# A change to a kernel

A Trainium2 kernel in raw Bass. Each change is traced through the code before it is run; then its result is given, and at the end why.

## The inputs

From the reference program:

~~~python
kernel_name = 'mk_early_fusion_embed_d1_tok_img1024_r4_1e73f5'
~~~

The reference program's inputs, by name, type and shape:

~~~text
x: float32 [8, 64, 256, 4]
x_txt: int32 [8, 128]
L0_tok_Wq_w: float32 [64, 64]
L0_tok_Wq_b: float32 [64]
L0_tok_Wk_w: float32 [64, 64]
L0_tok_Wk_b: float32 [64]
L0_tok_Wv_w: float32 [64, 64]
L0_tok_Wv_b: float32 [64]
L0_tok_w_bias: float32 [256, 256]
L0_tok_out_w: float32 [256, 256]
L0_tok_out_b: float32 [256]
L0_tok_ln_g: float32 [256]
L0_tok_ln_b: float32 [256]
L0_tok_local_mask: bool [256, 256]
L0_txt_emb: float32 [8000, 256]
L0_txt_Wq: float32 [4, 256, 256]
L0_txt_Wk: float32 [4, 256, 256]
L0_txt_Wv: float32 [4, 256, 256]
L0_txt_Wc: float32 [4, 256, 256]
L0_txt_W1: float32 [4, 256, 1024]
L0_txt_b1: float32 [4, 1024]
L0_txt_W2: float32 [4, 1024, 256]
L0_txt_b2: float32 [4, 256]
L0_txt_g1: float32 [4, 256]
L0_txt_be1: float32 [4, 256]
L0_txt_g2: float32 [4, 256]
L0_txt_be2: float32 [4, 256]
L0_attn_attention_mask: int32 [4, 1024]
L0_attn_Wq: float32 [256, 256]
L0_attn_bq: float32 [256]
L0_attn_Wqa: float32 [256, 256]
L0_attn_bqa: float32 [256]
L0_attn_Wk: float32 [256, 256]
L0_attn_bk: float32 [256]
L0_attn_Wka: float32 [256, 256]
L0_attn_bka: float32 [256]
L0_attn_Wv: float32 [256, 256]
L0_attn_bv: float32 [256]
L0_attn_gamma: float32 [256]
L0_attn_beta: float32 [256]
L0_ffn_w_g: float32 [256, 8]
L0_ffn_c_fc: float32 [8, 256, 1024]
L0_ffn_c_proj: float32 [8, 1024, 256]
~~~

## The kernel

This version passes the check below. Parts that the changes do not touch are left out, as marked.

~~~python
import concourse.bass as bass
from concourse import mybir
from contextlib import ExitStack
F32 = mybir.dt.float32
I32 = mybir.dt.int32
U32 = mybir.dt.uint32
U8 = mybir.dt.uint8
BF16 = mybir.dt.bfloat16
F32R = mybir.dt.float32r
ACT = mybir.ActivationFunctionType
ALU = mybir.AluOpType
AX = mybir.AxisListType
P = 128
B, F, L_TOK, HT = 8, 64, 256, 4
D = 256
DC = D // P
L_TXT = 128
VOCAB, H, KD, M, LAYERS = 8000, 16, 16, 1024, 4
MC = M // P
TPB = (L_TOK + L_TXT) // P
NT = B * TPB
E, TOPK = 8, 2
N = NT * P
# ... lines 24 to 26 left out
CT = 120
CTN = CAP // CT
HALF = CAP // 2
EPS = 1e-5
START = 64
# ... lines 32 to 49 left out
def program(nc, a, out):
    with ExitStack() as ctx:
        def sb(name, shape, dt=F32):
            return ctx.enter_context(nc.sbuf_tensor(name, shape, dt))
# ... lines 54 to 65 left out
        ps = ctx.enter_context(nc.psum_tensor("banks", [P, 8, 512], F32))
# ... lines 67 to 69 left out
        s["acc"] = nc.dram_tensor("mixed_rows", [N + P, D], F32, kind="Internal").ap()
# ... lines 71 to 134 left out
def load_text_layer(sp, s, lay, p):
# ... lines 136 to 138 left out
    for i, n in enumerate(("Wq", "Wk", "Wv")):
        sp.dma_start(w["qkv"][:, :, i, :], at(n)[bass.ds(lay, 1)].rearrange("o (c p) n -> p (o c) n", p=P)).then_inc(done, 16)
    sp.dma_start(w["wc"][:], at("Wc")[bass.ds(lay, 1)].rearrange("o (c p) n -> p (o c) n", p=P)).then_inc(done, 16)
    sp.dma_start(w["w1"][:], at("W1")[bass.ds(lay, 1)].rearrange("o (c p) n -> p (o c) n", p=P)).then_inc(done, 16)
    sp.dma_start(w["w2"][:], at("W2")[bass.ds(lay, 1)].rearrange("o (c p) n -> p (o c) n", p=P)).then_inc(done, 16)
    for i, n in enumerate(("b2", "g1", "be1", "g2", "be2")):
        sp.dma_start(w["vec"][:, i, :], at(n)[bass.ds(lay, 1), :].to_broadcast([P, D])).then_inc(done, 16)
    sp.dma_start(w["b1"][:], at("b1")[bass.ds(lay, 1), :].rearrange("o (c p) -> p (o c)", p=P), allow_slow_non_contiguous=True).then_inc(done, 16)
# ... lines 147 to 157 left out
def load_expert(sp, s, e):
    a, g, WS = s["a"], s["expert_phase"], s["expert_w"]["WS"]
    sp.dma_start(WS[:, 0, :].rearrange("p (c n) -> p c n", c=DC), a["L0_ffn_c_fc"][bass.ds(e, 1)].rearrange("o (c p) n -> p (o c) n", p=P)).then_inc(g["ew_loaded0"], 16)
    sp.dma_start(WS[:, 1, :].rearrange("p (c n) -> p c n", c=MC), a["L0_ffn_c_proj"][bass.ds(e, 1)].rearrange("o (c p) n -> p (o c) n", p=P)).then_inc(g["ew_loaded1"], 16)
def tok_phase(s, made):
# ... lines 163 to 169 left out
    nc, a, K, ident, Hs, ps, sb = s["nc"], s["a"], s["K"], s["ident"], s["Hs"], s["ps"], s["sb"]
    wraw = sb("tok_wraw", [F, 3, F])
    WT = sb("tok_wt", [F + 1, HT, 4 * F])
# ... lines 173 to 193 left out
    with blk:
        @blk.sync
        def _(sp):
# ... lines 197 to 202 left out
            for i, n in enumerate(("L0_tok_Wq_b", "L0_tok_Wk_b", "L0_tok_Wv_b")):
                sp.dma_start(WT[F:F + 1, :, i * F:(i + 1) * F], a[n].rearrange("(o h n) -> o h n", o=1, h=1).to_broadcast([1, HT, F])).then_inc(g["tb_load"], 16)
            sp.dma_start(WT[F:F + 1, :, 3 * F:], a["L0_tok_out_b"].rearrange("(o h n) -> o h n", o=1, n=F)).then_inc(g["tb_load"], 16)
# ... lines 206 to 215 left out
        def _(pool):
# ... lines 217 to 219 left out
            for b in range(B):
                pool.indirect_dma_start(out=Hs[:, b * TPB + 2, :], out_offset=None, in_=a["L0_txt_emb"],
                                        in_offset=bass.IndirectOffsetOnAxis(ap=ids[:, b:b + 1], axis=0)).then_inc(txt["sw_emb"], 16)
# ... lines 223 to 226 left out
        def _(pe):
            def project(t, lt):
# ... lines 229 to 232 left out
                for h in range(HT):
                    last = nc.tensor.matmul(ps[:, 2 * lt + h // 2, (h % 2) * 256:(h % 2) * 256 + 256],
                                            xv[:, h, lt * P:(lt + 1) * P], WT[:, h, :], start=True, stop=True)
# ... lines 236 to 248 left out
            def out_project(t, tt):
                pe.wait_ge(g["yt_done"], START + 2 * t + tt + 1)
                pe.wait_ge(g["tz_scaled"], START + 2 * t + tt)
                for c in range(DC):
                    last = nc.tensor.matmul(ps[:, 7, 0:D], YT[:, tt, c, :], ow[:, c, :], start=(c == 0), stop=(c == DC - 1))
                last.then_inc(g["o_done"], 1)
# ... lines 255 to 270 left out
            for t in range(B):
# ... lines 272 to 276 left out
                out_project(t, 0)
                if t + 1 < B:
                    mix(t + 1, 0)
                out_project(t, 1)
# ... lines 281 to 283 left out
        def _(act):
            def exps(t, lt):
                u = t % 2
                if lt == 0:
                    act.wait_ge(g["mix_done"], START + 2 * t - 2)
                    act.wait_ge(g["tz_scaled"], START + 2 * t - 2)
                act.wait_ge(g["proj_done"], START + 2 * t + lt + 1)
                v = ps[:, 2 * lt:2 * lt + 2, :].rearrange("p b (h f) -> p (b h) f", f=256)
                nc.scalar.activation(EK[:, u, lt, D:2 * D].rearrange("p (h f) -> p h f", f=F), v[:, :, F:2 * F], ACT.Exp)
                nc.scalar.activation(EQ[:, u, lt, :].rearrange("p (h f) -> p h f", f=F), v[:, :, 0:F], ACT.Exp, scale=-1.0)
                nc.scalar.activation(XR[:, u, lt, :].rearrange("p (h f) -> p h f", f=F), v[:, :, 3 * F:4 * F], ACT.Copy).then_inc(g["tokact_done"], 1)
# ... lines 295 to 302 left out
            for lt in range(2):
                exps(0, lt)
            for t in range(B):
                if t + 1 < B:
                    exps(t + 1, 0)
                    exps(t + 1, 1)
# ... lines 309 to 311 left out
        def _(dve):
            ch = Chain(dve, g["tok_chain"])
            ch.begin(0)
            def weigh(t, lt):
# ... lines 316 to 318 left out
                nc.vector.tensor_tensor(out=EK[:, u, lt, 0:D].rearrange("p (h f) -> p h f", f=F), in0=v[:, :, 2 * F:3 * F],
                                        in1=EK[:, u, lt, D:2 * D].rearrange("p (h f) -> p h f", f=F), op=ALU.mult).then_inc(g["ekv_done"], 1)
            def gate(t, tt):
                dve.wait_ge(g["mix_done"], START + 2 * t + tt + 1)
                dve.wait_ge(g["yt_tr"], START + 2 * t + tt - 1)
                ch.link(nc.vector.scalar_tensor_tensor(out=DEN[:, tt, :], in0=EQ[:, t % 2, tt, :], scalar=1.0, in1=ps[:, 4 + tt, D:2 * D], op0=ALU.add, op1=ALU.mult))
                ch.link(nc.vector.reciprocal(DEN[:, tt, :], DEN[:, tt, :]))
                nc.vector.tensor_tensor(out=Y[:, tt, :], in0=ps[:, 4 + tt, 0:D], in1=DEN[:, tt, :], op=ALU.mult).then_inc(g["y_done"], 1)
            def residual(t, tt):
                u = t % 2
                dve.wait_ge(g["o_done"], START + 2 * t + tt + 1)
                nc.vector.tensor_tensor(out=Z[:, u, tt, :], in0=ps[:, 7, 0:D], in1=XR[:, u, tt, :], op=ALU.add).then_inc(g["tz_scaled"], 1)
# ... lines 331 to 334 left out
                if tt == 1:
                    nc.vector.tensor_scalar(out=VE[:, u, :], in0=MV[:, u, :, 1], scalar1=EPS, scalar2=None, op0=ALU.add).then_inc(g["tvar_done"], 1)
            def norm(t, tt):
# ... lines 338 to 342 left out
                ch.link(nc.vector.tensor_scalar(out=z, in0=z, scalar1=MV[:, u, tt, 0:1], scalar2=RS[:, u, tt:tt + 1], op0=ALU.subtract, op1=ALU.mult))
                ch.link(nc.vector.tensor_tensor(out=z, in0=z, in1=gb[:, 0, :], op=ALU.mult))
                nc.vector.tensor_tensor(out=Hst(Hs, t * TPB + tt), in0=z, in1=gb[:, 1, :], op=ALU.add).then_inc(g["tok_out"], 1)
            dve.wait_ge(g["tm_load"], START + 32)
            nc.vector.tensor_tensor(out=wb[:], in0=wb[:], in1=msk[:].bitcast(U8), op=ALU.mult).then_inc(g["tw_mask"], 1)
            dve.wait_ge(s["consts_loaded"], 16)
            dve.wait_ge(g["tw_tr"], START + 1)
            for h in range(HT):
                nc.vector.tensor_copy(WT[0:F, h, 0:3 * F], ps[0:F, 0, 0:3 * F]).then_inc(g["tw_ready"], 1)
            nc.vector.tensor_copy(WT[0:F, :, 3 * F:], ident[0:F, None, 0:F].to_broadcast([F, HT, F])).then_inc(g["tw_ready"], 1)
# ... lines 353 to 359 left out
            ic.link(nc.vector.tensor_scalar(out=idn[:], in0=idf[:], scalar1=0.0, scalar2=float(VOCAB), op0=ALU.is_lt, op1=ALU.mult))
            ic.link(nc.vector.tensor_tensor(out=idf[:], in0=idf[:], in1=idn[:], op=ALU.add))
# ... lines 362 to 377 left out
def txt_phase(s, made):
    sem = s["sem"]
    if made is None:
        names = ["ids_loaded", "ids_chain", "ids_ready", "sw_emb", "emb_ready", "w_loaded0", "w_loaded1", "aids_ready", "ones_set",
                 "h_tr", "ht_done", "qk_mm", "q_done", "q2_done", "k_done", "k2_done", "v_mm", "v_done", "s_mm", "shift_done", "shift_tr", "shiftT_done", "strips_mm",
                 "st_mm", "exp_done", "pv_mm", "heads_read", "heads_done", "wc_mm", "z1_done", "var1_done", "rstd1_done", "h1_done", "h1b_done",
                 "h1_tr", "h1t_done", "ff1_mm", "ff1_done", "ff2_mm", "z2_done", "var2_done", "rstd2_done", "txt_out",
# ... lines 385 to 387 left out
    nc, a, K, ident, Hs, ps, sb = s["nc"], s["a"], s["K"], s["ident"], s["Hs"], s["ps"], s["sb"]
    G = 4
    NS = 8
    STEPS = 2 * LAYERS
# ... lines 392 to 409 left out
    H1B = sb("h1_b2", [P, 2, G, D])
    h1T = sb("h1T", [P, DC, G * P])
    F1T = sb("ff1T", [P, MC, G * P])
    ST = sb("txt_st", [P, 2, G, 6])
    MV = sb("txt_mv", [P, 2, G, 2])
# ... lines 415 to 421 stand in the diff
        return W[(t // 2) % 2]
    def weights_in(eng, t):
        if t % 2 == 0:
            lay = t // 2
            eng.wait_ge(g[f"w_loaded{lay % 2}"], START + 192 * (lay // 2) + 192)
    blk = nc.Block()
    with blk:
# ... lines 429 to 435 left out
        def _(pool):
# ... lines 437 to 441 left out
            def add_b2(t, j):
# ... lines 443 to 445 left out
                nc.gpsimd.tensor_tensor(out=H1B[:, t % 2, j, :], in0=Z[:, j, :], in1=w_of(t)["vec"][:, 0, :], op=ALU.add).then_inc(g["h1b_done"], 1)
            def rstd2(t, j):
                if t < 0:
                    return
                pool.wait_ge(g["var2_done"], START + G * t + j + 1)
# ... lines 451 to 465 stand in the diff
            for j in range(G):
                rstd2(STEPS - 1, j)
        @blk.tensor
        def _(pe):
            def h_columns(t, j):
# ... lines 471 to 478 left out
            def v_rows(t, j):
# ... lines 480 to 483 left out
                for c in range(DC):
                    last = nc.tensor.matmul(ps[:, BV[j % 2], 0:D], hT[:, c, j * P:(j + 1) * P], w_of(t)["qkv"][:, c, 2, :], start=(c == 0), stop=(c == DC - 1))
                last.then_inc(g["v_mm"], 1)
            def k_columns(t, dc):
                if dc == 0:
                    pe.wait_ge(g["v_done"], START + G * t + G)
                    pe.wait_ge(g["ht_done"], START + G * t + G)
                    if t > 0:
                        pe.wait_ge(g["exp_done"], START + 2 * NS * t)
                for c in range(DC):
                    last = nc.tensor.matmul(ps[:, BB + dc, :], w_of(t)["qkv"][:, c, 1, dc * P:(dc + 1) * P], hT[:, c, :], start=(c == 0), stop=(c == DC - 1))
                last.then_inc(g["qk_mm"], 1)
            def q_columns(t, dc):
                for c in range(DC):
                    last = nc.tensor.matmul(ps[:, BD[dc], :], w_of(t)["qkv"][:, c, 0, dc * P:(dc + 1) * P], hT[:, c, :], start=(c == 0), stop=(c == DC - 1))
                last.then_inc(g["qk_mm"], 1)
            def score(t, sl, i):
                j, c, r = sl // 2, sl % 2, 32 * i
                return nc.tensor.matmul(ps[:, BA + i % 2, (i // 2) * 256:(i // 2 + 1) * 256], QT[r:r + 32, c, j * P:(j + 1) * P],
# ... lines 503 to 525 left out
            def shift_columns(t, sl):
                pe.wait_ge(g["shift_done"], START + NS * t + sl + 1)
                nc.tensor.transpose(ps[:, BA, 0:P // 2].bitcast(BF16), NMP[:].rearrange("p b r -> p (b r)"), identB[:]).then_inc(g["shift_tr"], 1)
            def slot(t, sl):
                n = NS * t + sl
                pe.wait_ge(g["shiftT_done"], START + n + 1)
                if sl < 2:
                    pe.wait_ge(g["q2_done"], START + 2 * t + sl + 1)
                if sl == 0:
                    pe.wait_ge(g["k2_done"], START + 2 * t + 2)
                    pe.wait_ge(g["k_done"], START + 2 * t + 2)
                else:
                    pe.wait_ge(g["exp_done"], START + 2 * n)
                for i in (0, 1):
                    score_by_key(t, sl, i)
                if sl + 1 < NS:
                    scores_upper(t, sl + 1)
                for i in (0, 1):
                    last = shift(t, sl, i)
                last.then_inc(g["strips_mm"], 1)
                if sl > 0:
                    values(t, sl - 1)
                pe.wait_ge(g["strips_mm"], START + n + t + 2)
                if sl + 1 < NS:
                    scores_lower(t, sl + 1)
                for i in (2, 3):
                    score_by_key(t, sl, i)
                for i in (2, 3):
                    shift(t, sl, i).then_inc(g["st_mm"], 1)
# ... lines 555 to 566 left out
            def out_project(t, j):
                pe.wait_ge(g["heads_done"], START + G * t + j + 1)
                pe.wait_ge(g["h1t_done"], START + G * t + j)
                for c in range(DC):
                    last = nc.tensor.matmul(ps[:, BE, 0:D], OT[:, c, :], w_of(t)["wc"][:, c, :], start=(c == 0), stop=(c == DC - 1))
                last.then_inc(g["wc_mm"], 1)
            def h1_columns(t, j):
                pe.wait_ge(g["h1_done"], START + G * t + j + 1)
                for c in range(DC):
                    last = nc.tensor.transpose(ps[:, BE, D + c * P:D + (c + 1) * P], Z[:, j, c * P:(c + 1) * P], ident)
                last.then_inc(g["h1_tr"], 1)
            def up(t, m):
                if t < 0:
                    return
                if m < 2:
                    pe.wait_ge(g["q2_done"], START + 2 * (t + 1) + m + 1 if t + 1 < STEPS else START + 2 * STEPS)
                if m == 0:
                    pe.wait_ge(g["h1t_done"], START + G * t + G)
                if m >= 2:
                    pe.wait_ge(g["ff1_done"], START + MC * t + m - 1)
                for c in range(DC):
                    last = nc.tensor.matmul(ps[:, BD[m % 2], :], w_of(t)["w1"][:, c, m * P:(m + 1) * P], h1T[:, c, :], start=(c == 0), stop=(c == DC - 1))
                last.then_inc(g["ff1_mm"], 1)
# ... lines 590 to 597 stand in the diff
                    last = nc.tensor.matmul(ps[:, BD[j % 2], 0:D], F1T[:, m, j * P:(j + 1) * P], w_of(t)["w2"][:, m, :], start=(m == 0), stop=(m == MC - 1))
                if part == 1:
                    last.then_inc(g["ff2_mm"], 1)
            pe.wait_ge(g["emb_ready"], START + 1)
            pe.wait_ge(g["aids_ready"], START + 1 + DC)
# ... lines 603 to 607 left out
            k_columns(0, 0)
            q_columns(0, 0)
            k_columns(0, 1)
            scores_upper(0, 0)
            q_columns(0, 1)
# ... lines 613 to 674 stand in the diff
                    scores_lower(t + 1, 0)
                h1_columns(t, 3)
            for m in range(MC):
                up(STEPS - 1, m)
            for j in range(G):
                down(STEPS - 1, j, 0)
                down(STEPS - 1, j, 1)
        @blk.scalar
        def _(act):
# ... lines 684 to 686 left out
            def v_out(t, j):
                act.wait_ge(g["v_mm"], START + G * t + j + 1)
                nc.scalar.activation(VA[:, t % 2, j, :, 0:KD], ps[:, BV[j % 2], 0:D].rearrange("p (h k) -> p h k", k=KD), ACT.Copy).then_inc(g["v_done"], 1)
# ... lines 690 to 696 left out
            def shift_out(t, sl):
                act.wait_ge(g["shift_tr"], START + NS * t + sl + 1)
                for e in range(2):
                    last = nc.scalar.activation(NMT[:, sl % 2, e, :], ps[:, BA, 0:P // 2].bitcast(BF16), ACT.Copy, scale=K[:, C_ME + e:C_ME + e + 1])
                last.then_inc(g["shiftT_done"], 1)
            def exps(t, sl):
                n = NS * t + sl
                for x in range(2):
                    act.wait_ge(g["st_mm"], START + 2 * n + x + 1)
                    nc.scalar.activation(PR[:, n % 2, x, :], ps[:, BB + x, :], ACT.Exp).then_inc(g["exp_done"], 1)
            def h1_out(t, j):
                act.wait_ge(g["h1_tr"], START + G * t + j + 1)
                nc.scalar.activation(h1T[:, :, j * P:(j + 1) * P], ps[:, BE, D:2 * D].rearrange("p (c l) -> p c l", c=DC), ACT.Copy).then_inc(g["h1t_done"], 1)
            def relu(t, m):
                if t < 0:
                    return
                act.wait_ge(g["ff1_mm"], START + MC * t + m + 1)
                nc.scalar.activation(F1T[:, m, :], ps[:, BD[m % 2], :], ACT.Relu, bias=w_of(t)["b1"][:, m:m + 1]).then_inc(g["ff1_done"], 1)
# ... lines 715 to 718 left out
            for dc in range(DC):
                q_out(0, dc)
            for dc in range(DC):
                q_masked(0, dc)
            for t in range(STEPS):
# ... lines 724 to 744 stand in the diff
                shift_out(t, 5)
                h1_out(t, 0)
# ... lines 747 to 760 stand in the diff
                    v_out(t + 1, 2)
                    v_out(t + 1, 3)
                h1_out(t, 2)
                if more:
                    q_out(t + 1, 0)
                    q_masked(t + 1, 0)
                    q_out(t + 1, 1)
                h1_out(t, 3)
                if more:
                    q_masked(t + 1, 1)
            for m in range(MC):
                relu(STEPS - 1, m)
        @blk.vector
        def _(dve):
# ... lines 775 to 780 left out
            nc.vector.tensor_tensor(out=hv, in0=hv, in1=K[:, None, C_PE:C_PE + D].to_broadcast([P, B, D]), op=ALU.add).then_inc(g["emb_ready"], 1)
            ch = Chain(dve, g["txt_chain"])
            ch.begin(0)
            def k_out(t, dc):
                dve.wait_ge(g["qk_mm"], START + 4 * t + 2 * dc + 1)
                kt = ps[:, BB + dc, :].rearrange("p (g l) -> p g l", g=G)
                for e in range(2):
                    last = nc.vector.tensor_scalar(out=K2[:, dc, :, e, :], in0=kt, scalar1=K[:, C_EO + e:C_EO + e + 1], scalar2=None, op0=ALU.mult)
# ... lines 789 to 791 left out
            def row_max(t, sl):
                c = sl % 2
                dve.wait_ge(g["s_mm"], START + NS * t + sl + 1)
                ch.link(nc.vector.tensor_reduce(out=NM[:], in_=ps[:, BA:BA + 2, :].rearrange("p b (i l) -> p (b i) l", i=4), op=ALU.max, axis=AX.X, negate=True))
# ... lines 796 to 799 left out
            def heads_out(t, j):
                dve.wait_ge(g["pv_mm"], START + NS * t + 2 * j + 2)
                nc.vector.transpose(T1[:].rearrange("p a l -> p (a l)"), ps[:, BC, :]).then_inc(g["heads_read"], 1)
                dve.wait_ge(g["heads_read"], START + G * t + j + 1)
                ch.link(nc.vector.reciprocal(RC[:], T1[:, :, KD]))
                ch.link(nc.vector.tensor_tensor(out=T2[:], in0=T1[:, :, 0:KD], in1=RC[:, :, None].to_broadcast([P, 16, KD]), op=ALU.mult))
                dve.wait_ge(g["wc_mm"], START + G * t + j)
                nc.vector.transpose(OT[:].rearrange("p c l -> p (c l)"), T2[:].rearrange("p a k -> p (a k)")).then_inc(g["heads_done"], 1)
            def stats(z, i, j, t, count):
# ... lines 809 to 811 left out
                nc.vector.tensor_scalar(out=VE[:, i, j:j + 1], in0=MV[:, i, j, 1:2], scalar1=EPS, scalar2=None, op0=ALU.add).then_inc(g[count], 1)
            def norm(z, i, j, ga, be, to, count):
                ch.link(nc.vector.tensor_scalar(out=z, in0=z, scalar1=MV[:, i, j, 0:1], scalar2=RS[:, i, j:j + 1], op0=ALU.subtract, op1=ALU.mult))
                ch.link(nc.vector.tensor_tensor(out=z, in0=z, in1=ga, op=ALU.mult))
                nc.vector.tensor_tensor(out=to, in0=z, in1=be, op=ALU.add).then_inc(g[count], 1)
            def residual1(t, j):
# ... lines 818 to 820 left out
                nc.vector.tensor_tensor(out=Z[:, j, :], in0=ps[:, BE, 0:D], in1=Hst(Hs, tile_of(t, j)), op=ALU.add).then_inc(g["z1_done"], 1)
# ... lines 822 to 826 left out
            def residual2(t, j):
                if t < 0:
                    return
                dve.wait_ge(g["ff2_mm"], START + G * t + j + 1)
                dve.wait_ge(g["h1b_done"], START + G * t + j + 1)
                z = H1B[:, t % 2, j, :]
                nc.vector.tensor_tensor(out=z, in0=ps[:, BD[j % 2], 0:D], in1=z, op=ALU.add).then_inc(g["z2_done"], 1)
                dve.wait_ge(g["z2_done"], START + G * t + j + 1)
                stats(z, 1, j, t, "var2_done")
            def norm2(t, j):
                if t < 0:
                    return
                dve.wait_ge(g["rstd2_done"], START + G * t + j + 1)
                norm(H1B[:, t % 2, j, :], 1, j, w_of(t)["vec"][:, 3, :], w_of(t)["vec"][:, 4, :], Hst(Hs, tile_of(t, j)), "txt_out")
# ... lines 841 to 844 left out
            k_plain(0, 1)
            for t in range(STEPS):
                u = t - 1
                weights_in(dve, t)
                row_max(t, 1)
# ... lines 850 to 876 stand in the diff
                residual1(t, 3)
                if more:
                    k_plain(t + 1, 0)
                norm1(t, 3)
                if more:
# ... lines 882 to 884 left out
            for j in range(G):
                residual2(STEPS - 1, j)
                if j:
                    norm2(STEPS - 1, j - 1)
            norm2(STEPS - 1, G - 1)
GROUPS = ((0, 1), (2, 3), (4, 5), (6,), (7,))
ROW = D + 4
C_TOK, C_IDX, C_W0, C_W1 = D, D + 1, D + 2, D + 3
def mid_phase(s, made):
# ... lines 894 to 903 left out
    nc, a, K, ident, Hs, ps, sb = s["nc"], s["a"], s["K"], s["ident"], s["Hs"], s["ps"], s["sb"]
# ... lines 905 to 963 left out
    SI = sb("scatter_at", [P, NT, TOPK], I32)
# ... lines 965 to 982 left out
    with blk:
        @blk.sync
        def _(sp):
# ... lines 986 to 990 left out
            sp.dma_start(s["acc"][N:N + P, :], Z0[:, 0, 0:D]).then_inc(g["acc_filled"], 16)
            for n in range(NT):
                sp.wait_ge(g["attn_out"], START + n + 1)
                sp.dma_start(s["acc"][n * P:(n + 1) * P, :], Hs[:, n, :]).then_inc(g["acc_filled"], 16)
            sp.wait_ge(g["acc_filled"], START + 16 * (NT + 1))
        @blk.gpsimd
        def _(pool):
# ... lines 998 to 1003 left out
            def scatter(i, k, tiles):
# ... lines 1005 to 1008 left out
                for n in tiles:
                    pool.indirect_dma_start(out=s["xd"], out_offset=bass.IndirectOffsetOnAxis(ap=SI[:, n, k:k + 1], axis=0),
# ... lines 1011 to 1276 left out
        def _(dve):
# ... lines 1278 to 1281 left out
            def stats1(b):
# ... lines 1283 to 1292 left out
                nc.vector.tensor_scalar(out=VE[:, u, :], in0=MV[:, u, :, 1], scalar1=1.0 + EPS, scalar2=EPS * EPS, op0=ALU.mult, op1=ALU.add).then_inc(g["avar_done"], 1)
            def shift1(b):
                u = b % 2
                dve.wait_ge(g["arstd_done"], START + b + 1)
                nc.vector.scalar_tensor_tensor(out=SH[:, u, :], in0=MV[:, u, :, 0], scalar=-1.0, in1=RS[:, u, :], op0=ALU.mult, op1=ALU.mult).then_inc(g["shift1_done"], 1)
            def row_max1(n):
# ... lines 1299 to 1301 left out
                nc.vector.tensor_reduce(out=NM[:, 0, j:j + 1], in_=ps[:, B_QA[n % 2], D:2 * D], op=ALU.max, axis=AX.X, negate=True).then_inc(g["max1_done"], 1)
            def weigh_q(n):
# ... lines 1304 to 1308 left out
                nc.vector.scalar_tensor_tensor(out=WQ[:, j, :], in0=E1[:, j, :], scalar=RC[:, 0, j:j + 1], in1=ps[:, B_QA[n % 2], 0:D], op0=ALU.mult, op1=ALU.mult).then_inc(g["wq_done"], 1)
            def mix(n):
# ... lines 1311 to 1313 left out
                nc.vector.tensor_tensor(out=Mx[:, j, :], in0=ps[:, sum_bank(n, 0), 0:D], in1=KV[:, b % 2, j, 0:D], op=ALU.mult).then_inc(g["m_done"], 1)
            def row_max2(n):
                j = n % TPB
                dve.wait_ge(g["klog_mm"], START + n + 1)
                nc.vector.tensor_reduce(out=NM[:, 1, j:j + 1], in_=ps[:, sum_bank(n, 1), 0:D], op=ALU.max, axis=AX.X, negate=True).then_inc(g["max2_done"], 1)
            def weigh_k(n):
# ... lines 1320 to 1322 left out
                nc.vector.scalar_tensor_tensor(out=KW[:, j, :], in0=E2[:, j, :], scalar=RC[:, 1, j:j + 1], in1=Mx[:, j, :], op0=ALU.mult, op1=ALU.mult).then_inc(g["kw_done"], 1)
            def add_out(n):
                b, j = n // TPB, n % TPB
                dve.wait_ge(g["cum2_mm"], START + n + 1)
                nc.vector.tensor_tensor(out=TM[:, j, :], in0=ps[:, sum_bank(n, 2), 0:D], in1=KV[:, b % 2, j, D:2 * D], op=ALU.mult).then_inc(g["tm_done"], 1)
            def add_rows(n):
                dve.wait_ge(g["tm_done"], START + n + 1)
                nc.vector.tensor_tensor(out=Hst(Hs, n), in0=TM[:, n % TPB, :], in1=Hst(Hs, n), op=ALU.add).then_inc(g["attn_out"], 1)
            def stats3(b):
# ... lines 1332 to 1341 left out
                nc.vector.tensor_scalar(out=VE3[:], in0=MV3[:, :, 1], scalar1=EPS, scalar2=None, op0=ALU.add).then_inc(g["var3_done"], 1)
            def shift3(b):
                dve.wait_ge(g["rstd3_done"], START + b + 1)
                nc.vector.scalar_tensor_tensor(out=SH3[:], in0=MV3[:, :, 0], scalar=-1.0, in1=RS3[:], op0=ALU.mult, op1=ALU.mult).then_inc(g["shift3_done"], 1)
            def picks(i):
# ... lines 1347 to 1351 left out
                for k in range(TOPK):
                    top = TP[:, k, 0:nt]
                    index = X3[:, t0:t0 + nt, C_IDX] if k == 0 else ix
                    ch.link(nc.vector.tensor_reduce(out=top, in_=lg, op=ALU.max, axis=AX.X))
                    ch.link(nc.vector.tensor_tensor(out=eq, in0=lg, in1=top[:, :, None].to_broadcast([P, nt, E]), op=ALU.is_equal))
                    ch.link(nc.vector.tensor_tensor(out=eq, in0=eq, in1=rev, op=ALU.mult))
                    ch.link(nc.vector.tensor_reduce(out=index, in_=eq, op=ALU.max, axis=AX.X))
                    ch.link(nc.vector.tensor_tensor(out=oh[:, :, k, :], in0=rev, in1=index[:, :, None].to_broadcast([P, nt, E]), op=ALU.is_equal))
                    if k == 0:
                        ch.link(nc.vector.tensor_scalar(out=eq, in0=oh[:, :, 0, :], scalar1=-1.0, scalar2=1.0, op0=ALU.mult, op1=ALU.add))
                        ch.link(nc.vector.tensor_tensor(out=lg, in0=lg, in1=eq, op=ALU.mult))
                        ch.link(nc.vector.scalar_tensor_tensor(out=lg, in0=oh[:, :, 0, :], scalar=-3e38, in1=lg, op0=ALU.mult, op1=ALU.add))
# ... lines 1364 to 1366 left out
                for j in range(nt):
                    ch.link(nc.vector.tensor_tensor(out=CUM[:, j + 1, :, :].rearrange("p k e -> p (k e)"), in0=CUM[:, j, :, :].rearrange("p k e -> p (k e)"),
                                                    in1=oh[:, j, :, :].rearrange("p k e -> p (k e)"), op=ALU.add))
# ... lines 1370 to 1372 left out
            def weights(i):
                nt, t0 = TPB * len(GROUPS[i]), tiles_before(i)
                dve.wait_ge(g["gap_exp"], START + i + 1)
                ch.link(nc.vector.tensor_scalar(out=W1P[:, 0:nt], in0=GAP[:, 0:nt], scalar1=1.0, scalar2=None, op0=ALU.add))
                ch.link(nc.vector.reciprocal(X3[:, t0:t0 + nt, C_W0], W1P[:, 0:nt]))
                ch.link(nc.vector.tensor_tensor(out=X3[:, t0:t0 + nt, C_W1], in0=X3[:, t0:t0 + nt, C_W0], in1=GAP[:, 0:nt], op=ALU.mult))
            def slots(i):
# ... lines 1380 to 1388 left out
                nc.vector.tensor_tensor(out=at[:, :, 0, :], in0=inc[:, :, 0, :], in1=base[:, None, 0:E].to_broadcast([P, nt, E]), op=ALU.add)
                nc.vector.tensor_tensor(out=at[:, :, 1, :], in0=base[:, None, E:2 * E].to_broadcast([P, nt, E]), in1=inc[:, :, 1, :], op=ALU.subtract)
                ch.link(nc.vector.tensor_tensor(out=rk[:, :, 1, :], in0=inc[:, :, 1, :], in1=TOT[:, None, :].to_broadcast([P, nt, E]), op=ALU.add))
                nc.vector.sem_inc(g["ranks_read"], 1)
                flat = lambda x: x.rearrange("p t k e -> p (t k e)")
                ch.link(nc.vector.scalar_tensor_tensor(out=flat(ko), in0=flat(rk), scalar=float(CAP), in1=flat(OH[:, 0:nt, :, :]), op0=ALU.is_lt, op1=ALU.mult))
                ch.link(nc.vector.tensor_tensor(out=flat(at), in0=flat(at), in1=flat(ko), op=ALU.mult))
                nc.vector.tensor_reduce(out=kept, in_=ko, op=ALU.add, axis=AX.X)
                ch.link(nc.vector.tensor_reduce(out=sl, in_=at, op=ALU.add, axis=AX.X))
                trash = K[:, C_TRASH + TOPK * t0:C_TRASH + TOPK * (t0 + nt)].rearrange("p (t k) -> p t k", k=TOPK)
                ch.link(nc.vector.scalar_tensor_tensor(out=kept, in0=kept, scalar=-1.0, in1=trash, op0=ALU.add, op1=ALU.mult))
# ... lines 1400 to 1408 left out
            for c in range(DC):
                nc.vector.tensor_scalar(out=BQR[:, c, :], in0=ones, scalar1=COL[:, 2, c:c + 1], scalar2=None, op0=ALU.mult).then_inc(g["aw_rep"], 1)
# ... lines 1411 to 1413 left out
            nc.vector.tensor_scalar(out=W[:, :, 1, :], in0=ps[:, 1, :].rearrange("p (c n) -> p c n", n=D), scalar1=SCALE, scalar2=None, op0=ALU.mult).then_inc(g["aw_ready"], 1)
            dve.wait_ge(g["fold_mm"], START + 2)
            ch.link(nc.vector.tensor_tensor(out=BI[:, 1, :], in0=ps[:, 2, 0:D], in1=BI[:, 1, :], op=ALU.add))
            nc.vector.tensor_scalar(out=BI[:, 1, :], in0=BI[:, 1, :], scalar1=SCALE, scalar2=None, op0=ALU.mult).then_inc(g["aw_ready"], 1)
            nc.vector.tensor_scalar(out=WKA[:], in0=WKA[:], scalar1=SCALE, scalar2=None, op0=ALU.mult).then_inc(g["aw_ready"], 1)
            nc.vector.tensor_scalar(out=BKA[:], in0=BKA[:], scalar1=SCALE, scalar2=None, op0=ALU.mult).then_inc(g["aw_ready"], 1)
# ... lines 1420 to 1426 left out
            ch.link(nc.vector.tensor_scalar(out=ROWS[:], in0=BP[:, 0, :], scalar1=ident[0:3, 0:1], scalar2=None, op0=ALU.mult))
            ch.link(nc.vector.scalar_tensor_tensor(out=ROWS[:], in0=BP[:, 1, :], scalar=ident[0:3, 1:2], in1=ROWS[:], op0=ALU.mult, op1=ALU.add))
            nc.vector.scalar_tensor_tensor(out=ROWS[:], in0=BP[:, 2, :], scalar=ident[0:3, 2:3], in1=ROWS[:], op0=ALU.mult, op1=ALU.add).then_inc(g["bias_rows"], 1)
            shift1(1)
            dve.wait_ge(g["zeros_set"], START + 1)
            nc.vector.tensor_copy(Z0[:, :, C_TOK].bitcast(I32), K[:, C_SPARE:C_SPARE + 15]).then_inc(g["zeros_set"], 1)
            nc.vector.tensor_copy(X3[:, :, C_TOK].bitcast(I32), K[:, C_ROWID:C_ROWID + NT])
            nc.vector.memset(CUM[:, 0, :, :], 0.0)
            ch.link(nc.vector.tensor_scalar(out=REV[:], in0=K[:, C_IOTA:C_IOTA + E], scalar1=-1.0, scalar2=float(E), op0=ALU.mult, op1=ALU.add))
# ... lines 1436 to 1477 left out
def expert_phase(s, made):
    sem = s["sem"]
    if made is None:
        names = ["ew_loaded0", "ew_loaded1", "xe_loaded0", "xe_loaded1", "xe_tr", "xt_hi", "xt_done", "fc_mm", "w_split0", "w_split1",
                 "fc_hi", "fc_lo", "pj_hi", "pj_lo", "gelu_done", "g_hi", "g_split", "down_mm", "meta_eq", "meta_done", "ye_done", "sw_added0", "sw_added1", "out_stored"]
        return {n: sem(n) for n in names}
    g = made
    nc, a, K, ident, Hs, ps, sb = s["nc"], s["a"], s["K"], s["ident"], s["Hs"], s["ps"], s["sb"]
    TH = CTN // 2
    WS = s["expert_w"]["WS"]
    FC = [s["expert_w"]["FC"], [sb(f"w_fc_{x}1", [P, DC, M], F32R) for x in ("hi", "lo")]]
    PJ = [s["expert_w"]["PJ"], [sb(f"w_proj_{x}1", [P, MC, D], F32R) for x in ("hi", "lo")]]
    XE = s["shared"][0:CT, 0:2 * TH * ROW].rearrange("p (h t d) -> p h t d", h=2, t=TH)
    XT = [sb(f"x_expertT_{x}", [P, 2, DC, HALF], F32R) for x in ("hi", "lo")]
# ... lines 1492 to 1499 stand in the diff
    STEPS = 2 * E
    PIECES = 4
    PW = DC * M // PIECES
    def piece(n, i):
        if n % 2 == 1 and (n + 1) // 2 < E:
# ... lines 1505 to 1513 left out
    with blk:
        @blk.sync
        def _(sp):
            def rows_in(n):
                if n >= 2:
                    sp.wait_ge(g["xe_tr"], START + 2 * n - 2)
                    sp.wait_ge(g["meta_done"], START + n - 1)
                sp.dma_start(XE[:, n % 2, :, :], xd[n]).then_inc(g[f"xe_loaded{n % 2}"], 16)
            def weights_raw(x, which):
# ... lines 1523 to 1526 left out
                else:
                    sp.dma_start(WS[:, 1, :].rearrange("p (c n) -> p c n", c=MC), a["L0_ffn_c_proj"][x].rearrange("(c p) n -> p c n", p=P)).then_inc(g["ew_loaded1"], 16)
            for n in range(STEPS):
# ... lines 1530 to 1536 left out
            for h in range(2):
                sp.wait_ge(g[f"sw_added{h}"], 16 * E * TH)
            for i in range(2):
                sp.dma_start(out[i * (N // 4):(i + 1) * (N // 4), :], s["acc"][i * (N // 4):(i + 1) * (N // 4), :]).then_inc(g["out_stored"], 16)
            sp.wait_ge(g["out_stored"], START + 16 * 4)
        @blk.gpsimd
        def _(pool):
            for n in range(STEPS):
                for t in range(TH):
                    pool.wait_ge(g["ye_done"], START + n * TH + t + 1)
                    if t > 0:
# ... lines 1548 to 1554 stand in the diff
            def columns(n):
                h = n % 2
                pe.wait_ge(g[f"xe_loaded{h}"], START + 16 * (n // 2) + 16)
                pe.wait_ge(g["xt_done"], START + 2 * n)
                for c in range(DC):
                    for t in range(TH):
                        last = nc.tensor.transpose(ps[:, c, t * CT:(t + 1) * CT], XE[:, h, t, c * P:(c + 1) * P], ident[0:CT, 0:CT])
                    last.then_inc(g["xe_tr"], 1)
            def up(n):
                h, e = n % 2, n // 2
                if e == 0:
                    pe.wait_ge(g["w_split0"], START + 1)
                else:
                    pe.wait_ge(g["fc_lo"], START + PIECES * e)
                pe.wait_ge(g["xt_done"], START + 2 * n + 2)
                for m in range(MC):
                    pe.wait_ge(g["gelu_done"], START + n * MC + (m - 3))
                    for c in range(DC):
                        for x, y in PAIRS:
                            last = nc.tensor.matmul(ps[:, FCB[m % 4], 0:HALF], FC[e % 2][x][:, c, m * P:(m + 1) * P], XT[y][:, h, c, :],
                                                    start=((c, x, y) == (0, 0, 0)), stop=((c, x) == (DC - 1, 1)))
                    last.then_inc(g["fc_mm"], 1)
            def down(n):
                h, e = n % 2, n // 2
                if e == 0:
                    pe.wait_ge(g["w_split1"], START + 1)
                else:
                    pe.wait_ge(g["pj_lo"], START + PIECES * e)
                pe.wait_ge(g["g_split"], START + n * MC + MC)
                for t in range(TH):
                    pe.wait_ge(g["ye_done"], START + n * TH + (t - 1))
                    for m in range(MC):
                        for x, y in PAIRS:
                            last = nc.tensor.matmul(ps[0:CT, 5 + t % 2, 0:D], GH[x][:, h, m, t * CT:(t + 1) * CT], PJ[e % 2][y][:, m, :],
                                                    start=((m, x, y) == (0, 0, 0)), stop=((m, x) == (MC - 1, 1)))
                    last.then_inc(g["down_mm"], 1)
            columns(0)
            up(0)
            columns(1)
            for n in range(STEPS):
                if n + 1 < STEPS:
                    up(n + 1)
                if n + 2 < STEPS:
                    columns(n + 2)
                down(n)
        @blk.scalar
        def _(act):
            def weight_hi(n, i):
# ... lines 1603 to 1606 left out
                if i == 0:
                    act.wait_ge(g[f"ew_loaded{which}"], START + 16 * x + 16)
                    if which == 0:
                        act.wait_ge(g["fc_mm"], START + MC * (n - 1))
                    else:
                        act.wait_ge(g["down_mm"], START + TH * (n - 2))
                nc.scalar.activation(hi, raw, ACT.Copy).then_inc(g[("fc_hi", "pj_hi")[which]], 1)
            for n in range(STEPS):
                h = n % 2
                act.wait_ge(g["down_mm"], START + n * TH - TH)
                for m in range(MC):
                    act.wait_ge(g["fc_mm"], START + n * MC + m + 1)
                    act.wait_ge(g["g_split"], START + n * MC + m - 3)
                    nc.scalar.activation(G4[:, m % 4, :], ps[:, FCB[m % 4], 0:HALF], ACT.Gelu).then_inc(g["gelu_done"], 1)
                    act.wait_ge(g["gelu_done"], START + n * MC + m + 1)
# ... lines 1622 to 1625 left out
            for h in range(2):
                act.wait_ge(g[f"sw_added{h}"], 16 * E * TH)
            for i in range(2, 4):
                act.dma_start(out[i * (N // 4):(i + 1) * (N // 4), :], s["acc"][i * (N // 4):(i + 1) * (N // 4), :]).then_inc(g["out_stored"], 16)
        @blk.vector
        def _(dve):
            def rows_out(n):
                h = n % 2
                if n >= 2:
# ... lines 1635 to 1650 stand in the diff
                for c in range(DC):
                    dve.wait_ge(g["xe_tr"], START + 2 * n + (c + 1))
                    nc.vector.tensor_copy(XT[0][:, h, c, :], ps[:, c, 0:HALF]).then_inc(g["xt_hi"], 1)
                for c in range(DC):
                    dve.wait_ge(g["xt_hi"], START + 2 * n + (c + 1))
                    nc.vector.tensor_tensor(out=XT[1][:, h, c, :], in0=ps[:, c, 0:HALF], in1=XT[0][:, h, c, :].bitcast(F32), op=ALU.subtract).then_inc(g["xt_done"], 1)
# ... lines 1657 to 1663 left out
            def split_gelu(n):
                dve.wait_ge(g["down_mm"], START + n * TH - TH)
                for m in range(MC):
                    dve.wait_ge(g["g_hi"], START + n * MC + m + 1)
# ... lines 1668 to 1671 left out
            meta(0)
            split_gelu(0)
            columns_out(1)
            meta(1)
            for n in range(STEPS):
                if n + 1 < STEPS:
# ... lines 1678 to 1686 stand in the diff
    i = np.arange(P)
    k[:, C_ID:C_ID + P] = np.eye(P)
    k[:, C_TRI:C_TRI + P] = i[:, None] <= i[None, :]
    k[:, C_STRI:C_STRI + P] = i[:, None] < i[None, :]
    k[:, C_ONE:C_ONE + P] = 1.0
# ... lines 1692 to 1732 left out
~~~

## The check

Each version is built for the chip and then run in the instruction-level simulator with its race detector on. The run must end, and the outputs must be finite and agree with the reference within bounds. A version can fail by a data race, a semaphore race, a deadlock, NaN or inf, wrong values, a read of memory that it has not written, or a refusal by the build. The simulator fills memory that was never written with NaN and refuses most reads of bytes that still belong to an earlier tile.

## Change 1, to the kernel above

~~~diff
--- before.py
+++ after.py
@@ -415,7 +415,7 @@
     VE = sb("txt_ve", [P, 2, G])
     RS = sb("txt_rs", [P, 2, G])
     BA, BB, BC, BE, BD = 0, 2, 4, 5, (6, 7)
-    BV = (BA, BA + 1)
+    BV = (BA + 1, BA)
     def tile_of(t, j):
         return (t % 2) * (G * TPB) + j * TPB + 2
     def w_of(t):
@@ -451,15 +451,15 @@
                 nc.gpsimd.tensor_tensor(out=RS[:, 1, j:j + 1], in0=VE[:, 1, j:j + 1], in1=K[:, C_NHALF:C_NHALF + 1], op=ALU.pow).then_inc(g["rstd2_done"], 1)
             for t in range(STEPS):
                 weights_in(pool, t)
+                rstd2(t - 1, 0)
                 rstd1(t, 0)
+                rstd2(t - 1, 1)
                 add_b2(t, 0)
-                rstd2(t - 1, 0)
+                rstd2(t - 1, 2)
                 rstd1(t, 1)
+                rstd2(t - 1, 3)
                 add_b2(t, 1)
-                rstd2(t - 1, 1)
-                rstd2(t - 1, 2)
                 rstd1(t, 2)
-                rstd2(t - 1, 3)
                 add_b2(t, 2)
                 rstd1(t, 3)
                 add_b2(t, 3)
@@ -590,8 +590,8 @@
             def down(t, j, part):
                 if t < 0:
                     return
+                pe.wait_ge(g["ff1_done"], START + MC * t + (MC - 1 if (j, part) == (0, 0) else MC))
                 if part == 0:
-                    pe.wait_ge(g["ff1_done"], START + MC * t + MC)
                     if j >= 2:
                         pe.wait_ge(g["z2_done"], START + G * t + j - 1)
                 for m in range(4 * part, 4 * part + 4):
@@ -613,62 +613,63 @@
             scores_lower(0, 0)
             for t in range(STEPS):
                 u = t - 1
+                more = t + 1 < STEPS
                 up(u, 0)
                 shift_columns(t, 0)
                 up(u, 1)
                 slot(t, 0)
                 up(u, 2)
+                up(u, 3)
                 shift_columns(t, 1)
-                up(u, 3)
+                up(u, 4)
                 slot(t, 1)
-                up(u, 4)
+                up(u, 5)
+                up(u, 6)
                 shift_columns(t, 2)
-                up(u, 5)
+                up(u, 7)
                 slot(t, 2)
-                up(u, 6)
+                down(u, 0, 0)
                 shift_columns(t, 3)
-                up(u, 7)
+                down(u, 0, 1)
                 slot(t, 3)
                 out_project(t, 0)
-                down(u, 0, 0)
+                down(u, 1, 0)
                 shift_columns(t, 4)
-                down(u, 0, 1)
+                down(u, 1, 1)
                 slot(t, 4)
-                down(u, 1, 0)
+                down(u, 2, 0)
                 shift_columns(t, 5)
                 h1_columns(t, 0)
-                down(u, 1, 1)
+                down(u, 2, 1)
                 slot(t, 5)
                 out_project(t, 1)
-                down(u, 2, 0)
+                down(u, 3, 0)
                 shift_columns(t, 6)
-                down(u, 2, 1)
+                down(u, 3, 1)
                 slot(t, 6)
-                down(u, 3, 0)
-                down(u, 3, 1)
-                more = t + 1 < STEPS
-                shift_columns(t, 7)
-                h1_columns(t, 1)
-                slot(t, 7)
                 if more:
                     h_columns(t + 1, 0)
                     h_columns(t + 1, 1)
+                shift_columns(t, 7)
+                h1_columns(t, 1)
+                if more:
                     v_rows(t + 1, 0)
-                out_project(t, 2)
+                slot(t, 7)
                 if more:
                     h_columns(t + 1, 2)
                     v_rows(t + 1, 1)
+                out_project(t, 2)
                 values(t, 7)
                 if more:
                     h_columns(t + 1, 3)
                     v_rows(t + 1, 2)
                     v_rows(t + 1, 3)
+                    k_columns(t + 1, 0)
                 h1_columns(t, 2)
                 if more:
-                    k_columns(t + 1, 0)
+                    q_columns(t + 1, 0)
                 out_project(t, 3)
                 if more:
-                    q_columns(t + 1, 0)
                     k_columns(t + 1, 1)
                     scores_upper(t + 1, 0)
                     q_columns(t + 1, 1)
@@ -724,21 +725,22 @@
                 u = t - 1
                 if u >= 0:
                     weights_in(act, u)
+                more = t + 1 < STEPS
                 relu(u, 0)
                 shift_out(t, 0)
                 relu(u, 1)
                 exps(t, 0)
                 relu(u, 2)
+                relu(u, 3)
                 shift_out(t, 1)
-                relu(u, 3)
+                relu(u, 4)
                 exps(t, 1)
-                relu(u, 4)
+                relu(u, 5)
+                relu(u, 6)
                 shift_out(t, 2)
-                relu(u, 5)
+                relu(u, 7)
                 exps(t, 2)
-                relu(u, 6)
                 shift_out(t, 3)
-                relu(u, 7)
                 exps(t, 3)
                 shift_out(t, 4)
                 exps(t, 4)
@@ -747,14 +749,15 @@
                 exps(t, 5)
                 shift_out(t, 6)
                 exps(t, 6)
-                more = t + 1 < STEPS
-                shift_out(t, 7)
-                h1_out(t, 1)
-                exps(t, 7)
                 if more:
                     h_out(t + 1, 0)
                     h_out(t + 1, 1)
+                shift_out(t, 7)
+                h1_out(t, 1)
+                if more:
                     v_out(t + 1, 0)
+                exps(t, 7)
+                if more:
                     h_out(t + 1, 2)
                     v_out(t + 1, 1)
                     h_out(t + 1, 3)
@@ -850,27 +853,27 @@
                 row_max(t, 2)
                 row_max(t, 3)
                 heads_out(t, 0)
+                residual2(u, 0)
                 row_max(t, 4)
                 residual1(t, 0)
+                residual2(u, 1)
                 norm1(t, 0)
                 row_max(t, 5)
                 heads_out(t, 1)
-                residual2(u, 0)
+                norm2(u, 0)
+                residual2(u, 2)
                 row_max(t, 6)
                 residual1(t, 1)
-                residual2(u, 1)
+                norm2(u, 1)
+                residual2(u, 3)
                 norm1(t, 1)
-                norm2(u, 0)
                 row_max(t, 7)
-                residual2(u, 2)
-                residual2(u, 3)
+                norm2(u, 2)
+                norm2(u, 3)
                 heads_out(t, 2)
-                norm2(u, 1)
                 residual1(t, 2)
-                norm2(u, 2)
+                heads_out(t, 3)
                 norm1(t, 2)
-                norm2(u, 3)
-                heads_out(t, 3)
                 more = t + 1 < STEPS
                 if more:
                     k_out(t + 1, 0)
@@ -1492,8 +1495,9 @@
     G4 = sb("gelu_raw", [P, 4, HALF])
     GH = [sb(f"gelu_{x}", [P, 2, MC, HALF], F32R) for x in ("hi", "lo")]
     YO = s["shared"][0:CT, 2 * TH * ROW:2 * TH * (ROW + D)].rearrange("p (h t d) -> p h t d", h=2, t=TH)
-    TI = sb("token_of", [CT, 4, TH], I32)
-    WT = sb("weight_of", [CT, 4, 3, TH])
+    RING = 8
+    TI = sb("token_of", [CT, RING, TH], I32)
+    WT = sb("weight_of", [CT, RING, 3, TH])
     PAIRS = ((0, 0), (0, 1), (1, 0))
     xd = s["xd"][0:SLOTS, :].rearrange("(s t p) d -> s p t d", t=TH, p=CT)
     FCB = (2, 3, 4, 7)
@@ -1548,7 +1552,7 @@
                         pool.wait_ge(g[f"sw_added{n % 2}"], 16 * (TH * (n // 2) + t))
                     elif n > 0:
                         pool.wait_ge(g[f"sw_added{1 - n % 2}"], 16 * TH * ((n + 1) // 2))
-                    pool.indirect_dma_start(out=s["acc"], out_offset=bass.IndirectOffsetOnAxis(ap=TI[:, n % 4, t:t + 1], axis=0),
+                    pool.indirect_dma_start(out=s["acc"], out_offset=bass.IndirectOffsetOnAxis(ap=TI[:, n % RING, t:t + 1], axis=0),
                                             in_=YO[:, n % 2, t, :], in_offset=None, compute_op=ALU.add).then_inc(g[f"sw_added{n % 2}"], 16)
         @blk.tensor
         def _(pe):
@@ -1635,16 +1639,16 @@
                     dve.wait_ge(g[f"sw_added{h}"], 16 * TH * (n // 2))
                 for t in range(TH):
                     dve.wait_ge(g["down_mm"], START + n * TH + t + 1)
-                    nc.vector.tensor_scalar(out=YO[:, h, t, :], in0=ps[0:CT, 5 + t % 2, 0:D], scalar1=WT[:, n % 4, 2, t:t + 1], scalar2=None, op0=ALU.mult).then_inc(g["ye_done"], 1)
+                    nc.vector.tensor_scalar(out=YO[:, h, t, :], in0=ps[0:CT, 5 + t % 2, 0:D], scalar1=WT[:, n % RING, 2, t:t + 1], scalar2=None, op0=ALU.mult).then_inc(g["ye_done"], 1)
             def meta(n):
                 h, e = n % 2, n // 2
                 col = XE[:, h, :, :]
                 index = float(E - e)
-                nc.vector.scalar_tensor_tensor(out=WT[:, n % 4, 0, :], in0=col[:, :, C_IDX], scalar=index, in1=col[:, :, C_W0], op0=ALU.is_equal, op1=ALU.mult)
-                nc.vector.scalar_tensor_tensor(out=WT[:, n % 4, 1, :], in0=col[:, :, C_IDX], scalar=index, in1=col[:, :, C_W1], op0=ALU.not_equal, op1=ALU.mult)
-                nc.vector.tensor_copy(TI[:, n % 4, :], col[:, :, C_TOK].bitcast(I32)).then_inc(g["meta_eq"], 1)
+                nc.vector.scalar_tensor_tensor(out=WT[:, n % RING, 0, :], in0=col[:, :, C_IDX], scalar=index, in1=col[:, :, C_W0], op0=ALU.is_equal, op1=ALU.mult)
+                nc.vector.scalar_tensor_tensor(out=WT[:, n % RING, 1, :], in0=col[:, :, C_IDX], scalar=index, in1=col[:, :, C_W1], op0=ALU.not_equal, op1=ALU.mult)
+                nc.vector.tensor_copy(TI[:, n % RING, :], col[:, :, C_TOK].bitcast(I32)).then_inc(g["meta_eq"], 1)
                 dve.wait_ge(g["meta_eq"], START + n + 1)
-                nc.vector.tensor_tensor(out=WT[:, n % 4, 2, :], in0=WT[:, n % 4, 0, :], in1=WT[:, n % 4, 1, :], op=ALU.add).then_inc(g["meta_done"], 1)
+                nc.vector.tensor_tensor(out=WT[:, n % RING, 2, :], in0=WT[:, n % RING, 0, :], in1=WT[:, n % RING, 1, :], op=ALU.add).then_inc(g["meta_done"], 1)
             def columns_out(n):
                 h = n % 2
                 dve.wait_ge(g["fc_mm"], START + n * MC - MC)
@@ -1678,9 +1682,8 @@
                     split_gelu(n + 1)
                 if n + 2 < STEPS:
                     columns_out(n + 2)
+                    meta(n + 2)
                 rows_out(n)
-                if n + 2 < STEPS:
-                    meta(n + 2)
 def _constants():
     import numpy as np
     k = np.zeros((P, C_ALL), np.float32)
~~~

### Trace

1. Hunks in order.
 - `BV` becomes (1, 0): the PSUM banks of `v_rows` and `v_out`.
 - Pool: `rstd2(t-1, ·)` moves ahead of `rstd1` and `add_b2`; semaphores var2_done, rstd2_done, h1b_done.
 - `down`: the ff1_done wait is now on both parts, with MC-1 for (0,0); F1T, banks 6 and 7.
 - PE step: `up`/`down` run earlier, `h_columns(t+1,0..1)` precede `shift_columns(t,7)`, `v_rows(t+1,0)` precedes `slot(t,7)`, and `k_columns`/`q_columns` move up.
 - ACT: the matching order of `relu`, `h_out` and `v_out`.
 - DVE: `residual2` and `norm2` move up; `heads_out(t,3)` precedes `norm1(t,2)`.
 - Expert: TI and WT rings grow from 4 to 8, and `meta(n+2)` precedes `rows_out(n)`.

2. BV. Does `v_rows(t+1,0)` in bank 1 hit live scores? Scores of slot 7 lie in banks 0 and 1, and `row_max(t,7)` reads `ps[:, BA:BA+2, :]`. `shift_columns(t,7)` waits shift_done 8t+8, which follows that read. It then writes only bank 0, which ACT reads in `shift_out`. So bank 1 is free. `slot(t,7)` issues no scores for a next slot; its `score_by_key` work belongs to the BB side. `v_rows(t+1,1)` in bank 0 follows `slot(t,7)`, whose shiftT_done wait 8t+8 covers both ACT reads of bank 0. With the old BV, v row 0 would have met `shift_out` in bank 0; the swap removes that. `scores_upper(t+1,0)` comes after `k_columns(t+1,0)`, which waits v_done 4(t+1)+4, so both banks have been read.

3. The `down` wait. For (0,0), ff1_done ≥ 8u+7 means relu 0..6 are complete. Part 0 reads F1T m=0..3 and writes bank 6, last read by relu(6). relu(7) reads bank 7. Part 1 waits 8u+8 before reading m=4..7, and `down(u,1,0)` enters bank 7 under the same full count. `down(u,2,0)` waits z2_done 4u+1 and `down(u,3,0)` waits 4u+2, the preceding readers of their banks. Closed.

4. PE against ACT for the FFN, t=1, u=0. PE: up0, shift0, up1, slot0, up2, up3, shift1, up4, slot1, up5, up6, shift2, up7, slot2. ACT: relu0, shift_out0, relu1, exps0, relu2, relu3, shift_out1, relu4, exps1, relu5, relu6, shift_out2, relu7, exps2. up(3) needs ff1_done 2 (relu1), up(6) needs 5 (relu4), up(7) needs 6 (relu5). Each relu sits on ACT behind PE work issued earlier than its user. `down(0,0,1)` needs relu7, ahead of exps2. No cycle, and t=0 returns from every u=-1 call.

5. DVE against PE, middle of the step. `residual2(u,0)` precedes `row_max(t,4)`; its ff2_mm comes from `down(u,0,1)`, ahead of `slot(t,3)`, which produces those scores. `residual2(u,1)` needs `down(u,1,1)`, behind `shift_columns(t,4)`, which needs only row_max 4, already issued. `residual2(u,2)` needs `down(u,2,1)`. In front of it PE waits h1_done for `h1_columns(t,0)`; `norm1(t,0)` is earlier on DVE. `residual2(u,3)` needs `down(u,3,1)` behind shift 6 and out_project 1; row_max 6 and heads_out 1 are earlier. `row_max(t,7)` then uses scores from slot 6. All run forward.

6. Pool: rstd2(u,0), rstd1(t,0), rstd2(u,1), add_b2(t,0), rstd2(u,2), rstd1(t,1), rstd2(u,3), add_b2(t,1). DVE supplies var2 0, var1 0, var2 1, h1 0, var2 2, var1 1, var2 3, h1 1 in that order. `norm2(u,0)` and `norm2(u,1)` need rstd2 0 and 1, both early. `norm1(t,1)` needs rstd1(t,1), which stands behind var2 2, already issued. All four calls per step remain, so the cumulative thresholds keep their meaning. H1B[u%2] and H1B[t%2] are different slots.

7. End of the step. `h_columns(t+1,j)` reads the tiles that `norm2(t-1,j)` writes, since `tile_of` uses t%2. `norm2(u,0)` and `norm2(u,1)` now precede `row_max(t,7)`, so those two transposes ahead of shift 7 do not close a loop. ACT has h_out 0 and 1 ahead of shift_out 7, matching PE.
 Which bank does `h_columns` use, and under which wait? Its body is left out. A bank in BA would destroy the scores of slot 7. BD would be safe if its wait is on z2_done: residual2(u,2) and (u,3) are both issued ahead of row_max 7, so such a wait ends. If it relied on txt_out of `norm2(u,1)` alone, `residual2(u,3)` now follows that norm. The old order already put `norm2(u,0)` ahead of `residual2(u,2)`, so under a BD choice txt_out of `norm2(u,0)` alone did not cover column 0's bank. The printed lines show no fault; this stays an uncertainty.

8. Tail. PE: shift7, h1c1, v0, slot7, hc2, v1, out2, values7, hc3, v2, v3, k0, h1c2, q0, out3, k1. ACT: shift_out7, h1_out1, v_out0, exps7, h_out2, v_out1, h_out3, v_out2, v_out3, h1_out2, q_out0. DVE: row_max7, norm2 2, norm2 3, heads2, residual1 2, heads3, norm1 2, k_out0, residual1 3.
 heads3 waits pv_mm 8t+8 from values7, and wc_mm 4t+3 from out2; neither needs norm1 2. h1c2 waits norm1 2, with k0 ahead of it. k0 needs v_done, from v_out3, ahead of h1_out2, and exp_done 16(t+1), from exps7. out3 waits h1t_done 4t+3, so BE is not written under `h1_out(t,2)`. `heads_out(t,3)` overwrites OT only after wc_mm 4t+3. q0 enters bank 6 after ht_done in k0; hc2 and hc3 depend on norm2 2 and 3, behind all of residual2. No cycle.

9. WAR on hT and VA: `h_out(t+1,0)` overwrites hT, whose readers for step t fed qk_mm and v_mm, consumed by ACT earlier. `v_out(t+1,0)` writes VA[(t+1)%2], while values(t,6..7) read VA[t%2]. Closed.

10. Expert ring. Could `meta(n+2)` overwrite indices that a scatter still reads? Slot (n+2)%8 last held n-6. For n=6 it writes slot 0; `rows_out(2)` waited `sw_added0` 16·TH, the completion of scatter 0. With ring 4, `meta(4)` before `rows_out(2)` would have overwritten slot 0 ahead of that wait; eight slots remove this. XE for n+2 is loaded, since `columns_out(n+2)` waited xe_tr. At n=13, meta(15) precedes rows_out(13). rows_out(15) waits down_mm, which depends on ye_done from rows_out(14), later in DVE's strict FIFO (the Trainium skill's PSUM page). Every reader and writer of the ring uses RING. Growth is 64·TH bytes per partition, small; the total cannot be formed.

11. Weighing. The riskiest printed access is `v_rows(t+1,0)` in bank 1 ahead of slot 7, closed by the shift_done wait in `shift_columns`. The orders on four engines agree, and ring depth matches the moved `meta`. The remaining risk is the bank and wait inside `h_columns`, where a fault would be a data race. Forecast: the version should pass.

Verdict before the run: it passes the check (chance of passing: 80 in 100).

### Result

The version passed the check. It also gave the right result on a Trainium2 chip.

## Why change 1 passed

A near version failed with a data race:

~~~text
PsumBankConflict: PSUM bank conflict (core 0): Activation READ(banks) and the earlier PE WRITE(banks) both use PSUM bank 6, partitions 0-31, and nothing orders them: the earlier instruction is PE instruction #2187 and engine Activation is only synchronized with PE instructions through #2181.
Prior Instruction I-4383 :  PE Matmult out=[dt.float32@banks_set+3072:[[4096, 128], [1, 256]]] in=[dt.float32@w_21_set+768:[[2048, 128], [1, 256]], dt.float32@ff1T_set+1536:[[4096, 128], [1, 128]]] start_tensor_calc=False stop_tensor_calc=False tile_size=(128, 128) tile_position=(0, 0) 
[cut]
~~~

From that version to this one:

~~~diff
--- before.py
+++ after.py
@@ -591,5 +591,5 @@
                 if t < 0:
                     return
-                pe.wait_ge(g["ff1_done"], START + MC * t + 4 * part + 4)
+                pe.wait_ge(g["ff1_done"], START + MC * t + (MC - 1 if (j, part) == (0, 0) else MC))
                 if part == 0:
                     if j >= 2:
~~~

The easiest place to break is the first write of `down(u, 0, 0)` into `ps[:, BD[0], 0:D]`, bank 6. `relu` reads that bank for m = 0, 2, 4 and 6. This version waits for ff1_done START + 8u + 7, so relu 0 to 6 have finished. relu(7) reads bank 7. Part 1, which needs F1T m = 4 to 7, and every later part wait for all eight.

The near version waited `START + MC * t + 4 * part + 4`. For (0, 0) that covers only relu 0 to 3, which suffices for the F1T slices read but not for the bank written. The message names a PE write at `banks_set+3072` (6 · 512) from `ff1T_set+1536` (m = 3, j = 0) and an Activation read of bank 6.

The read is likely relu(6) in the closing loop after the steps. Its ff1_mm wait would order it behind up(6), ending at #2181; two matmuls of up(7) and four of `down` then reach #2187. Inside the step loop, `slot(t, 2)` waits for shiftT_done from `shift_out(t, 2)`, which ACT issues after relu(6). ACT is strict FIFO by the Trainium skill's PSUM page, so that wait protects bank 6 there.

The rule is in the message and in the PSUM page: two engines must be ordered per bank and quadrant.

The trace in hindsight. Step 3 decided it: it counts relu 0 to 6 under 8u+7 and names relu(6) as the last reader of bank 6. Its argument does not depend on the step loop, so it also covers the closing loop, though the trace never walks that tail separately. Step 7 left the bank and wait of `h_columns` open because its body is left out; the pass shows no fault there in this order, but not which line protects it. Steps 2, 8 and 9 also lean on left-out bodies: `score_by_key`, `h_columns` and `values`. The remarks in steps 2 and 10 on the old `BV` and a ring of 4 are not run.

To carry over. When a wait on a producer's count is relaxed to what a matmul reads, also count the readers of the PSUM bank it writes, and do so in the drain after the loop, where waits of neighbouring work no longer help.
